# A change to a kernel

A Trainium2 kernel in raw Bass. Each change is traced through the code before it is run; then its result is given, and at the end why.

## The inputs

From the reference program:

~~~python
kernel_name = 'mk_vit_tower_cls_d2_tok_img768_r4_c0331a'
~~~

The reference program's inputs, by name, type and shape:

~~~text
x: float32 [4, 3, 64, 64]
cls_tok: float32 [1, 1, 192]
L0_tok_W0: float32 [64, 48]
L0_tok_b0: float32 [64]
L0_tok_W1: float32 [64, 192]
L0_tok_b1: float32 [64]
L0_tok_W2: float32 [64, 768]
L0_tok_b2: float32 [64]
L0_tok_Wf: float32 [192, 192]
L0_tok_bf: float32 [192]
L0_tok_idx0: int32 [4096]
L0_tok_idx1: int32 [1024]
L0_tok_idx2: int32 [256]
L0_attn_sc_token: float32 [1, 196, 192]
L0_attn_W_qkv: float32 [192, 576]
L0_attn_W_proj: float32 [192, 192]
L0_attn_b_proj: float32 [192]
L0_ffn_phi: float32 [192, 32, 32]
L0_ffn_scale: float32 [1]
L0_ffn_w1: float32 [32, 192, 768]
L0_ffn_b1: float32 [32, 768]
L0_ffn_w2: float32 [32, 768, 192]
L0_ffn_b2: float32 [32, 192]
L1_attn_w_in: float32 [576, 192]
L1_attn_b_in: float32 [576]
L1_attn_w_sf: float32 [576, 3]
L1_attn_b_sf: float32 [576]
L1_attn_h: float32 [48, 512]
L1_attn_norm_w: float32 [192]
L1_attn_w_out: float32 [192, 192]
L1_attn_b_out: float32 [192]
L1_ffn_router_w: float32 [192, 8]
L1_ffn_wi: float32 [8, 192, 768]
L1_ffn_wo: float32 [8, 768, 192]
~~~

## The kernel

This version passes the check below. Parts that the changes do not touch are left out, as marked.

~~~python
from contextlib import ExitStack
import concourse.bass as bass
from concourse import mybir
STAGES = 5
P = 128
B = 4
D = 192
DC = 2
DK = D // DC
NP_ = 256
JT = NP_ // P
TAIL = B * JT
NT = TAIL + 1
L = NP_ + 1
QUAD = 32
# ... lines 16 to 21 left out
AXX = mybir.AxisListType.X
ds = bass.ds
def bc(ap, axis, n):
    v = ap.unsqueeze(axis)
    return v.broadcast_to([*v.shape[:axis], n, *v.shape[axis + 1:]])
# ... lines 27 to 30 left out
        self.ps = ctx.enter_context(nc.psum_tensor("banks", [P, 8, 512], F32))
        self.ident = self.sb("ident", [P, P])
        self.h = self.sb("h", [P, NT, D])
        self.xn = self.sb("xn", [P, NT, D])
        self.xt = self.sb("xt", [DK, DC, NT * P])
# ... lines 36 to 40 left out
        self.ones = self.sb("ones", [P, P])
        self.s_half, self.s_ones = self.sem("half_ready"), self.sem("ones_ready")
        self.preload = []
        self.s_ident = self.sem("ident_loaded")
    def sb(self, name, shape, dt=F32, ctx=None):
        return (ctx or self.ctx).enter_context(self.nc.sbuf_tensor(name, shape, dt))
    def sem(self, name):
        s = self.nc.alloc_semaphore(name=name)
        if self.in_stage:
            self.stage_sems.append(s)
        return s
class Norm:
# ... lines 53 to 59 left out
        self.turned = k.sem(f"{tag}_norm_turned")
        self.xt_ready = k.sem(f"{tag}_norm_xt_ready")
# ... lines 62 to 78 left out
    def tensor(self, pe, src_ready=None):
        k = self.k
        src_ready = src_ready or self.normed
        for t in range(NT):
            pe.wait_ge(src_ready, t + 1)
            for c in range(DC):
                at = (t % 2) * 2 * P + c * P
# ... lines 86 to 88 left out
    def scalar(self, act):
        k = self.k
        for g in range((NT + 1) // 2):
            n = min(2, NT - 2 * g)
            act.wait_ge(self.turned, 2 * g + n)
            act.activation(
                k.xt[:, :, 2 * g * P:(2 * g + n) * P].rearrange("p c (t q) -> p t c q", t=n),
                k.ps[0:DK, g, 0:2 * n * P].rearrange("p (t c q) -> p t c q", t=n, c=DC),
                ACT.Copy).then_inc(self.xt_ready, 1)
NORM_BANKS = (NT + 1) // 2
# ... lines 99 to 102 left out
def stage_tok(k, a):
    nc, ps = k.nc, k.ps
    with ExitStack() as st:
        def sb(name, shape, dt=F32):
            return k.sb(name, shape, dt, st)
# ... lines 108 to 133 left out
        cls_in = k.sem("tok_cls_loaded")
# ... lines 135 to 144 left out
        with nc.Block() as block:
            @block.sync
            def _(sp):
# ... lines 148 to 150 left out
                sp.dma_start(k.ident[:, :], a["ident"]).then_inc(k.s_ident, 16)
# ... lines 152 to 161 left out
                for b in range(B):
                    sp.dma_start(k.h[QUAD * b:QUAD * b + 1, TAIL, :], a["cls"]).then_inc(cls_in, 16)
                for dst, src, loaded in k.preload:
                    sp.dma_start(dst, src).then_inc(loaded, 16)
                sp.wait_ge(cls_in, 16 * B)
            @block.gpsimd
            def _(pool):
                pool.memset(k.h[:, TAIL, :], 0.0).then_inc(cls_zero, 1)
                pool.memset(k.half[:, :], -0.5).then_inc(k.s_half, 1)
                pool.memset(k.ones[:, :], 1.0).then_inc(k.s_ones, 1)
# ... lines 172 to 185 left out
            def _(pe):
# ... lines 187 to 206 left out
                for b in range(B):
                    mm = pe.transpose(ps[0:96, 5, b * P:(b + 1) * P],
                                      g1b[:, b, :], k.ident[:, :])
# ... lines 210 to 220 left out
                for i in range(2):
                    pe.wait_ge(by0, i + 1)
                    for b in range(B):
                        mm = pe.transpose(ps[0:48, i, b * P:(b + 1) * P],
                                          g0b[:, i, b, :], k.ident[:, :])
# ... lines 226 to 232 left out
                for t in range(TAIL):
                    b, j = t // JT, t % JT
# ... lines 235 to 241 left out
            def _(act):
                for i in range(2):
                    act.wait_ge(tr2, i + 1)
                    act.activation(x2t[:, i, :, :].rearrange("p b q -> p (b q)"), ps[0:48, i, :],
                                   ACT.Copy).then_inc(xt2, 1)
                act.wait_ge(zm2, 1)
                for i in range(2):
                    act.activation(z2[:, 2 * i:2 * i + 2, :].rearrange("p b d -> p (b d)"),
                                   ps[0:16, 3 + i, 0:2 * D], ACT.Copy).then_inc(zr2, 1)
                act.wait_ge(zm1, 1)
                for i in range(2):
                    act.activation(z1[0:64, 2 * i:2 * i + 2, :].rearrange("p b d -> p (b d)"),
                                   ps[0:64, 6 + i, 0:2 * D], ACT.Copy).then_inc(zr1, 1)
                act.wait_ge(ym0, 2)
                act.activation(y0t[:, 512:1024], ps[0:E_TOK, 5, :], ACT.Identity,
                               bias=tb[:, 0:1]).then_inc(yr0[1], 1)
            @block.vector
            def _(dve):
                dve.wait_ge(ym2, 1)
                dve.tensor_scalar(y2t[:, :], ps[0:E_TOK, 2, 0:64], tb[:, 2:3], None,
                                  ALU.add).then_inc(yr2, 1)
# ... lines 263 to 269 left out
                dve.tensor_scalar(y1t[:, :], ps[0:E_TOK, 2, 256:512], tb[:, 1:2], None,
                                  ALU.add).then_inc(yr1, 1)
                for i in range(2):
                    dve.wait_ge(got0[i], 256)
                    dve.tensor_copy(g0b[:, i, :, :].rearrange("p b (g c) -> p b g c", c=3),
                                    g0[:, i, :, :].rearrange("p g (b c) -> p b g c", b=B)
                                    ).then_inc(by0, 1)
                for i in range(2):
                    dve.wait_ge(tr0, i + 1)
                    dve.tensor_copy(
                        x0t[:, :].rearrange("p (b j q) -> p b j q", b=B, j=2)[:, :, i, :],
                        ps[0:48, i, :].rearrange("p (b q) -> p b q", b=B)).then_inc(xt0, 1)
                dve.wait_ge(ym0, 1)
                dve.tensor_scalar(y0t[:, 0:512], ps[0:E_TOK, 2, :], tb[:, 0:1], None,
                                  ALU.add).then_inc(yr0[0], 1)
                for b in range(B):
                    dve.wait_ge(hm, JT * (b + 1))
                    dve.tensor_copy(k.h[:, JT * b:JT * b + JT, :].rearrange("p t d -> p (t d)"),
                                    ps[:, (3, 4, 6, 7)[b], 0:JT * D]).then_inc(hr, 1)
def store(k, out):
    stored = k.sem("out_stored")
    with k.nc.Block() as block:
        @block.sync
        def _(sp):
            for b in range(B):
                sp.dma_start(out[b, 1:L, :].rearrange("(j p) d -> p j d", p=P),
                             k.h[:, JT * b:JT * (b + 1), :]).then_inc(stored, 16)
                sp.dma_start(out[b, 0:1, :], k.h[QUAD * b:QUAD * b + 1, TAIL, :]).then_inc(stored, 16)
            sp.wait_ge(stored, 16 * 2 * B)
# ... lines 299 to 536 stand in the diff
    def rows(w):
        return w.reshape(DC, DK, -1).transpose(1, 0, 2)
    def quarters(w):
        o = np.zeros((D, HEADS, QUAD), w.dtype)
# ... lines 541 to 555 stand in the diff
ES = EX * SL
HID = 768
HJ = HID // P
R = P // SL
EC = EX // R
L2_TINY = 1e-24
def alloc_soft(k, a, st):
    k.w1 = [k.sb(f"soft_w1_{r}", [DK, DC, HID], F32, st) for r in range(R)]
    k.w2 = [k.sb(f"soft_w2_{r}", [P, HJ, D], F32, st) for r in range(R)]
    k.b1 = k.sb("soft_b1", [P, EX, HJ], F32, st)
    k.b2 = k.sb("soft_b2", [EX, D], F32, st)
    k.scale = k.sb("soft_scale", [DK, 1], F32, st)
    k.s_w = [k.sem(f"soft_w_loaded{r}") for r in range(R)]
    k.s_soft = k.sem("soft_small_loaded")
    k.preload += [(k.b1[:, :, :], a["sb1"], k.s_soft), (k.b2[:, :], a["sb2"], k.s_soft),
                  (k.scale[:, :], a["sscale"].broadcast_to([DK, 1]), k.s_soft)]
    for r in range(R):
        k.preload += [(k.w1[r][:, :, :], a["sw1"][r], k.s_w[r]), (k.w2[r][:, :, :], a["sw2"][r], k.s_w[r])]
def stage_soft(k, a):
    nc, ps = k.nc, k.ps
    with ExitStack() as st:
        slots = k.sb("slots", [DK, DC, EX, B * SL], F32, st)
        cwt = k.sb("combine_t", [P, EC, NT * P], F32, st)
        cst = k.sb("expert_share_t", [EX, NT * P], F32, st)
        soft_dispatch(k, a, slots, cwt, cst)
        soft_experts(k, a, slots, cwt, cst)
def soft_dispatch(k, a, slots, cwt, cst):
    nc, ps = k.nc, k.ps
    ORDER = [TAIL, *range(TAIL)]
    with ExitStack() as st:
        def sb(name, shape, dt=F32):
            return k.sb(name, shape, dt, st)
# ... lines 588 to 609 left out
        norm = Norm(k, "soft")
# ... lines 611 to 615 left out
        logit, me_r, ngm_r, sub, exped, f0_r = (
            k.sem(f"soft_{n}") for n in ("logits", "expert_max", "max", "shifted", "exp", "max_factor"))
        se_r, fs_r, zi_r, f_r, cs_r, dw_r, cw_r, g_r = (
            k.sem(f"soft_{n}") for n in ("sums", "weighted_sums", "zinv", "f", "share", "dw", "cw", "g"))
# ... lines 620 to 622 left out
        with nc.Block() as block:
# ... lines 624 to 627 left out
            def _(pool):
                pool.memset(half[:, :], -0.5).then_inc(half_r, 1)
                norm.gpsimd(pool)
# ... lines 631 to 635 left out
                for n, t in enumerate(ORDER):
# ... lines 637 to 641 left out
                    pool.tensor_tensor(cw[:, n % 2, :].rearrange("p (e s) -> p e s", e=EX),
                                       ex[:, n % 2, :].rearrange("p (e s) -> p e s", e=EX),
                                       bc(f[:, t, :], 2, SL), ALU.mult).then_inc(cw_r, 1)
            @block.tensor
            def _(pe):
                pe.wait_ge(sq_r, 2)
                for c in range(2):
                    for d in range(DC):
                        mm = pe.matmul(ps[0:DK, 5 + c, :], k.ones[0:DK, 0:DK],
# ... lines 651 to 654 left out
                pe.wait_ge(norm.xt_ready, NORM_BANKS)
# ... lines 656 to 664 left out
                def turn(n):
                    pe.wait_ge(cw_r, n + 1)
                    if n >= 1:
                        pe.wait_ge(cwt_r, 2 * n)
                    for e in range(EC):
                        mm = pe.transpose(ps[:, 4 + e // 4, (e % 4) * P:(e % 4 + 1) * P],
                                          cw[:, n % 2, e * P:(e + 1) * P], k.ident[:, :])
                    mm.then_inc(cw_t, 1)
                def slot_inputs(b):
                    pe.wait_ge(dw_r, 2 * b + 3)
                    for q in range(4):
# ... lines 676 to 684 left out
                        row = slice(QUAD * b, QUAD * b + 1)
# ... lines 686 to 701 left out
            def _(act):
# ... lines 703 to 705 left out
                for t in range(NT):
                    act.wait_ge(norm.normed, t + 1)
                    act.activation(dw[:, 0, 0:D], k.xn[:, t, :], ACT.Square,
                                   accum_out=ss[:, t:t + 1]).then_inc(ss_r, 1)
                    act.wait_ge(ss_r, t + 1)
                norm.scalar(act)
                for n in range(NT):
                    t = ORDER[n]
                    act.wait_ge(sub, n + 1)
                    act.activation(ex[:, n % 2, :], ex[:, n % 2, :], ACT.Exp).then_inc(exped, 1)
                    act.wait_ge(ngm_r, n + 1)
                    act.activation(f0[:, t, :], me[:, t, :], ACT.Exp,
                                   bias=ngm[:, t:t + 1]).then_inc(f0_r, 1)
                    act.wait_ge(cw_t, n + 1)
                    for c in range(2):
                        act.activation(cwt[:, 4 * c:4 * c + 4, t * P:(t + 1) * P],
                                       ps[:, 4 + c, :].rearrange("p (e q) -> p e q", e=4),
                                       ACT.Copy).then_inc(cwt_r, 1)
# ... lines 724 to 737 left out
            def _(dve):
# ... lines 739 to 754 left out
                def shift(n):
# ... lines 756 to 766 left out
                    dve.tensor_reduce(ngm[:, t:t + 1], me[:, t, :], AXX, ALU.max,
                                      negate=True).then_inc(ngm_r, 1)
# ... lines 769 to 794 left out
def soft_experts(k, a, slots, cwt, cst):
    nc, ps = k.nc, k.ps
    with ExitStack() as st:
# ... lines 798 to 803 left out
        with nc.Block() as block:
# ... lines 805 to 812 left out
            def _(pe):
# ... lines 814 to 847 left out
                for b in range(B):
                    at = TAIL * P + QUAD * b
# ... lines 850 to 854 left out
            def _(act):
                with act.Fori(0, EC) as i:
                    for r in range(R):
                        for j in range(HJ):
                            if j % 3 == 0:
                                act.wait_ge(l1, (i * R + r) * 2 + j // 3 + 1)
                            ins = act.activation(
                                hid[:, r % 2, j, :],
                                ps[:, 2 * (r % 2) + j // 3, (j % 3) * P:(j % 3 + 1) * P], ACT.Gelu,
                                bias=k.b1[:, ds(i * R + r, 1), j])
# ... lines 865 to 867 left out
            def _(dve):
# ... lines 869 to 876 left out
                for g in range(TAIL // 2):
                    dve.wait_ge(comb, 2 * g + 2)
                    hh = k.h[:, 2 * g:2 * g + 2, :].rearrange("p t d -> p (t d)")
                    dve.tensor_tensor(hh, hh, ps[:, g, 0:2 * D], ALU.add).then_inc(added, 1)
                for b in range(B):
                    dve.wait_ge(comb_c, b + 1)
                    hh = k.h[QUAD * b:QUAD * b + 1, TAIL, :]
# ... lines 884 to 909 left out
def hyena_inputs(k, a, xs):
    nc, ps = k.nc, k.ps
    with ExitStack() as st:
        def sb(name, shape, dt=F32):
            return k.sb(name, shape, dt, st)
# ... lines 915 to 923 left out
        norm = Norm(k, "hy")
# ... lines 925 to 928 left out
        with nc.Block() as block:
# ... lines 930 to 943 left out
            def _(pe):
                norm.tensor(pe)
                pe.wait_ge(w_in, 80)
                for b in range(B):
                    if b == 3:
                        pe.wait_ge(norm.xt_ready, NORM_BANKS)
                    for j in range(JT):
                        for d in range(DC):
                            at = (j * DC + d) * P
# ... lines 953 to 971 left out
                def turn(q):
                    pe.wait_ge(c2, q + 1)
                    if q >= 1:
                        pe.wait_ge(xr, 3 * q)
                    main, cls = (1, 0) if q < 2 else (0, NP_)
                    for j in range(JT):
                        for b in range(B):
                            mm = pe.transpose(ps[:, 6 + j, b * DK:(b + 1) * DK],
                                              uc[:, q % 2, b, main + j * P:main + (j + 1) * P],
                                              k.ident[0:DK, 0:DK])
                    for b in range(B):
                        mm = pe.matmul(ps[0:1, 3 * (q % 2) + 2, P + b * DK:P + (b + 1) * DK],
                                       uc[:, q % 2, b, cls:cls + 1], k.ident[0:DK, 0:DK], start=True, stop=True)
                    mm.then_inc(tm, 1)
# ... lines 986 to 992 left out
            def _(act):
# ... lines 994 to 1001 left out
                def bias(q):
                    u, main, cls = (uf, 3, 2) if q < 2 else (ub, 0, NP_)
# ... lines 1004 to 1030 left out
            def _(dve):
# ... lines 1032 to 1034 left out
                for q in range(UC):
# ... lines 1036 to 1039 left out
                    u, at = (uf, (0, 1, 2)) if q < 2 else (ub, (2, 1, 0))
# ... lines 1041 to 1048 left out
def hyena_mix(k, a, xs):
    nc, ps = k.nc, k.ps
    (x0, x0c), (x1, x1c), (xv, xvc) = xs
    GN = HG * B
    with ExitStack() as st:
        def sb(name, shape, dt=F32):
            return k.sb(name, shape, dt, st)
# ... lines 1056 to 1073 left out
        ms_r, mse_r, rms_r, yn_r, yn_t, yt_r, proj, h1, h2 = (
# ... lines 1075 to 1077 left out
        with nc.Block() as block:
# ... lines 1079 to 1114 left out
            def _(pe):
# ... lines 1116 to 1138 left out
                for t in range(NT):
                    pe.wait_ge(yn_r, t + 1)
                    for d in range(DC):
                        at = (t % 2) * 2 * P + d * P
# ... lines 1143 to 1238 left out
    nc, ps = k.nc, k.ps
    with ExitStack() as st:
        def sb(name, shape, dt=F32):
            return k.sb(name, shape, dt, st)
        rw = sb("router_w", [DK, DC, SE])
        tri = sb("before", [P, P])
# ... lines 1245 to 1250 left out
        zeros = sb("zeros", [P, D])
# ... lines 1252 to 1276 left out
        norm = Norm(k, "switch")
        c_in, zero, cleared = (k.sem(f"switch_{n}") for n in ("consts_loaded", "zeros_ready", "scratch_clear"))
# ... lines 1279 to 1591 left out
~~~

## The check

Each version is built for the chip and then run in the instruction-level simulator with its race detector on. The run must end, and the outputs must be finite and agree with the reference within bounds. A version can fail by a data race, a semaphore race, a deadlock, NaN or inf, wrong values, a read of memory that it has not written, or a refusal by the build. The simulator fills memory that was never written with NaN and refuses most reads of bytes that still belong to an earlier tile.

## Change 1, to the kernel above

~~~diff
--- before.py
+++ after.py
@@ -299,238 +299,381 @@
 HEADS = 12
 DH = D // HEADS
 HC = 3
+HG4 = 4
 SC = 196
 NK = L + SC
-KT = 4
-KR = -(-NK // KT)
-NKP = KT * KR
-STEPS = HEADS * JT + 1
+VW = QUAD
+K_TILES = ((0, P), (P, P), (2 * P, 99), (2 * P + 98, 99))
+V_ROWS = (P, P, 98, 99)
+CHUNKS = B * HC
+N_ATTN_W = 8 + B
 def alloc_attn(k, a, st):
     k.wq = k.sb("wq", [DK, DC, HC * P], F32, st)
     k.wk = k.sb("wk", [DK, DC, HC * P], F32, st)
     k.wv = k.sb("wv", [DK, DC, D], F32, st)
-    k.wp = k.sb("wp", [DK, DC, D], F32, st)
-    k.bp = k.sb("bp", [1, D], F32, st)
-    k.head_of_row = k.sb("head_of_row", [P, HC, HEADS], F32, st)
-    k.head_dims = k.sb("head_dims", [HEADS, D], F32, st)
-    k.xb = k.sb("xb", [DK, DC, NKP], F32, st)
+    k.wp = k.sb("wp", [P, HC, D], F32, st)
+    k.head_mask = k.sb("head_mask", [P, HC, QUAD], F32, st)
+    k.sum_of_row = k.sb("sum_of_row", [P, P], F32, st)
+    k.one_row = k.sb("one_row", [P, 1], F32, st)
+    k.sct = k.sb("sct", [DK, DC, SC], F32, st)
+    k.x2 = k.sb("x2", [DK, DC, B, 98], F32, st)
     k.s_attn_w = k.sem("attn_weights_loaded")
     k.preload += [(dst, a[n], k.s_attn_w) for dst, n in (
         (k.wq[:, :, :], "wq"), (k.wk[:, :, :], "wk"), (k.wv[:, :, :], "wv"), (k.wp[:, :, :], "wp"),
-        (k.bp[:, :], "bp"), (k.head_of_row[:, :, :], "head_of_row"),
-        (k.head_dims[:, :], "head_dims"), (k.xb[:, :, L:NKP], "sct"))]
+        (k.head_mask[:, :, :], "head_mask"), (k.sum_of_row[:, :], "sum_of_row"),
+        (k.one_row[:, :], "one_row"), (k.sct[:, :, :], "sct"))]
+    for b in range(B):
+        k.preload += [(k.x2[:, :, b, 1:98], a["sct"][:, :, 0:97], k.s_attn_w)]
 def stage_attn(k, a):
     nc, ps = k.nc, k.ps
     with ExitStack() as st:
         def sb(name, shape, dt=F32):
             return k.sb(name, shape, dt, st)
-        qt = sb("qt", [P, HC, L])
-        kt = sb("kt", [P, HC, NKP])
-        vt = sb("vt", [KR, KT, D])
-        qc = sb("qc", [P, HC, HEADS])
-        prob = sb("prob", [P, 3, NKP])
-        pt = sb("pt", [KR, 3, KT * P])
-        nmax = sb("nmax", [P, STEPS])
-        rsum = sb("rsum", [P, STEPS])
-        rinv = sb("rinv", [P, STEPS])
-        on = sb("on", [P, JT, D])
-        oc = sb("oc", [HEADS, D])
-        ot = sb("ot", [DK, JT, DC, P])
-        otc = sb("otc", [DK, DC, P])
+        xq = sb("xq", [DK, DC, B, L])
+        qt = sb("qt", [P, HC, B, L])
+        kt = sb("kt", [P, HC, B, NK])
+        vt = sb("vt", [P, 3 * B + 1, HEADS * VW])
+        qc = sb("qc", [P, HC, B, QUAD])
+        nmc = sb("nmc", [P, 1])
+        pcr = sb("pcr", [P, NK])
+        pct = sb("pct", [P, 4, P])
+        nm = sb("nm", [P, 2, JT, P])
+        qa = sb("qa", [P, 2, NP_])
+        pt = sb("pt", [P, 4, 2, 2, L])
+        oc = sb("oc", [P, 2, L])
+        rinv = sb("rinv", [P, 2, JT, HG4])
+        rwide = sb("rwide", [P, 2, JT, P])
+        ot = sb("ot", [P, 2, HC, NP_])
+        clso = sb("clso", [P, B, HC])
+        rcls = sb("rcls", [P, CHUNKS])
+        otc = sb("otc", [P, HC, P])
         norm = Norm(k, "attn")
-        xb_r = k.sem("attn_xb_ready")
-        zero = k.sem("attn_pads_zero")
-        q_m, k_m, v_m = (k.sem(f"attn_{n}_product") for n in "qkv")
-        q_r, k_r, v_r = (k.sem(f"attn_{n}_ready") for n in "qkv")
-        qc_r = k.sem("attn_cls_q_ready")
-        score, negmax, exped = (k.sem(f"attn_{n}") for n in ("scores", "negmax", "exp"))
-        turned, pt_r, pv = (k.sem(f"attn_{n}") for n in ("probs_turned", "pt_ready", "pv"))
-        rinv_r, on_r, on_t, ot_r = (k.sem(f"attn_{n}") for n in ("rinv", "out_scaled", "out_turned", "ot"))
-        otc_m, otc_r, proj, h_r = (k.sem(f"attn_{n}") for n in ("cls_turned", "cls_ot", "proj", "h_added"))
-        proj_c = k.sem("attn_cls_proj")
-        LAG = 2
+        zero, ones_r = k.sem("attn_pads_zero"), k.sem("attn_v_ones")
+        xq_r, x2_r = k.sem("attn_xq_ready"), k.sem("attn_x2_ready")
+        ksc_m, v3_m, ksc_r, v3_r = (k.sem(f"attn_{n}") for n in ("ksc", "v3", "ksc_ready", "v3_ready"))
+        q_m, k_m, v_m, v2_m = (k.sem(f"attn_{n}_product") for n in ("q", "k", "v", "v2"))
+        q_r, k_r, v_r, v2_r = (k.sem(f"attn_{n}_ready") for n in ("q", "k", "v", "v2"))
+        qc_r, sc_m, nmc_r, pcr_r, pct_m, pct_r = (
+            k.sem(f"attn_cls_{n}") for n in ("q", "scores", "negmax", "exp", "turned", "pt"))
+        score, maxed, mrow, qa_r = (k.sem(f"attn_{n}") for n in ("scores", "negmax", "max_rows", "q_less_max"))
+        scored_t, exped, cls_in, pv = (k.sem(f"attn_{n}") for n in ("scores_t", "exp", "cls_columns", "pv"))
+        oc_r, clso_r, sums_t, rinv_r, rwide_r, rinv_b, ot_r = (
+            k.sem(f"attn_{n}") for n in ("out_copied", "cls_out", "sums_turned", "rinv", "rinv_wide",
+                                         "rinv_spread", "ot"))
+        proj, h_r = k.sem("attn_proj"), k.sem("attn_h_added")
+        csum, rcls_r, otc_r, proj_c = (k.sem(f"attn_cls_{n}") for n in ("sums", "rinv", "ot", "proj"))
         with nc.Block() as block:
             @block.gpsimd
             def _(pool):
-                pool.memset(prob[:, :, NK:NKP], 0.0).then_inc(zero, 1)
+                pool.memset(vt[:, :, :], 0.0).then_inc(zero, 1)
+                pool.memset(nm[:, :, :, :], 0.0).then_inc(zero, 1)
                 pool.memset(otc[:, :, :], 0.0).then_inc(zero, 1)
+                pool.wait_ge(zero, 3)
+                pool.memset(vt[:, :, DH:HEADS * VW:VW], 1.0).then_inc(ones_r, 1)
                 norm.gpsimd(pool)
+                def widen(n):
+                    pool.wait_ge(rinv_r, n + 1)
+                    pool.tensor_copy(rwide[:, n % 2, :, :].rearrange("p j (g q) -> p j g q", g=HG4),
+                                     bc(rinv[:, n % 2, :, :], 3, QUAD)).then_inc(rwide_r, 1)
+                for n in range(CHUNKS):
+                    b, c = n // HC, n % HC
+                    for i in range(4):
+                        g, t = i // 2 * 2, i % 2 * 2
+                        s, kr = 4 * n + i, P if i % 2 == 0 else 99
+                        if s == 0:
+                            pool.wait_ge(pct_r, 2)
+                        if s >= 4:
+                            pool.wait_ge(pv, s - 3)
+                        at = QUAD * b + 4 * c + g
+                        pool.tensor_copy(pt[0:kr, s % 4, :, :, NP_],
+                                         pct[0:kr, t:t + 2, at:at + 2].rearrange("p t g -> p g t")
+                                         ).then_inc(cls_in, 1)
+                        if i == 0 and n >= 1:
+                            widen(n - 1)
+                    pool.wait_ge(oc_r, n + 1)
+                    pool.tensor_copy(clso[:, b, c:c + 1], oc[:, n % 2, NP_:L]).then_inc(clso_r, 1)
+                widen(CHUNKS - 1)
             @block.tensor
             def _(pe):
+                pe.wait_ge(k.s_attn_w, 16 * N_ATTN_W)
+                for c in range(HC):
+                    for d in range(DC):
+                        mm = pe.matmul(ps[:, 5 + c, 0:SC], k.wk[:, d, c * P:(c + 1) * P], k.sct[:, d, :],
+                                       start=d == 0, stop=d == DC - 1)
+                    mm.then_inc(ksc_m, 1)
+                for d in range(DC):
+                    mm = pe.matmul(ps[0:99, 5, 256:256 + D], k.sct[:, d, 97:SC], k.wv[:, d, :],
+                                   start=d == 0, stop=d == DC - 1)
+                mm.then_inc(v3_m, 1)
                 norm.tensor(pe)
-                pe.wait_ge(k.s_attn_w, 16 * 8)
-                pe.wait_ge(k.s_ones, 1)
-                pe.wait_ge(zero, 2)
-                pe.wait_ge(norm.xt_ready, NORM_BANKS)
-                with pe.Fori(0, B) as i:
-                    pe.wait_ge(xb_r, i * 2 + 2)
+                for b in range(B):
+                    if b == 0:
+                        pe.wait_ge(xq_r, NORM_BANKS)
+                        pe.wait_ge(x2_r, 1)
+                        pe.wait_ge(ksc_r, HC)
+                        pe.wait_ge(v3_r, 1)
                     for c in range(HC):
+                        if b > 0:
+                            pe.wait_ge(q_r, (b - 1) * HC + c + 1)
                         for d in range(DC):
-                            mm = pe.matmul(ps[:, c, 0:L], k.wq[:, d, c * P:(c + 1) * P],
-                                           k.xb[:, d, 0:L], start=d == 0, stop=d == DC - 1)
+                            mm = pe.matmul(ps[:, c, 0:L], k.wq[:, d, c * P:(c + 1) * P], xq[:, d, b, :],
+                                           start=d == 0, stop=d == DC - 1)
                         mm.then_inc(q_m, 1)
                     for c in range(HC):
+                        if b > 0:
+                            pe.wait_ge(k_r, (b - 1) * HC + c + 1)
                         for d in range(DC):
-                            mm = pe.matmul(ps[:, 3 + c, 0:NKP], k.wk[:, d, c * P:(c + 1) * P],
-                                           k.xb[:, d, :], start=d == 0, stop=d == DC - 1)
+                            mm = pe.matmul(ps[:, 3 + c, 0:L], k.wk[:, d, c * P:(c + 1) * P], xq[:, d, b, :],
+                                           start=d == 0, stop=d == DC - 1)
                         mm.then_inc(k_m, 1)
-                    for t in range(KT):
+                    if b > 0:
+                        pe.wait_ge(v_r, b)
+                    for t in range(JT):
                         for d in range(DC):
-                            mm = pe.matmul(ps[0:KR, 6 + t // 2, (t % 2) * D:(t % 2 + 1) * D],
-                                           k.xb[:, d, t * KR:(t + 1) * KR], k.wv[:, d, :],
-                                           start=d == 0, stop=d == DC - 1)
-                        mm.then_inc(v_m, 1)
-                    def scores(s):
-                        h, j = s // JT, s % JT
-                        c, g = h // 4, h % 4
-                        if s < 3:
-                            pe.wait_ge(q_r, i * HC + HC)
-                            pe.wait_ge(k_r, i * HC + HC)
-                        else:
-                            pe.wait_ge(exped, i * STEPS + s - 2)
-                        if s < STEPS - 1:
-                            row = slice(QUAD * g, QUAD * g + DH)
-                            pe.matmul(ps[:, s % 3, 0:NK], qt[row, c, j * P:(j + 1) * P],
-                                      kt[row, c, 0:NK], start=True, stop=True).then_inc(score, 1)
-                        else:
-                            pe.wait_ge(qc_r, i + 1)
-                            for c in range(HC):
-                                mm = pe.matmul(ps[0:HEADS, s % 3, 0:NK], qc[:, c, :], kt[:, c, 0:NK],
-                                               start=c == 0, stop=c == HC - 1)
-                            mm.then_inc(score, 1)
-                    def turn(s):
-                        pe.wait_ge(exped, i * STEPS + s + 1)
-                        if s >= 3:
-                            pe.wait_ge(pt_r, i * STEPS + s - 2)
-                        for t in range(KT):
-                            mm = pe.transpose(ps[0:KR, 3 + s % 3, t * P:(t + 1) * P],
-                                              prob[:, s % 3, t * KR:(t + 1) * KR], k.ident[:, :])
-                        mm.then_inc(turned, 1)
-                    def values(s):
-                        pe.wait_ge(pt_r, i * STEPS + s + 1)
-                        if s == 0:
-                            pe.wait_ge(v_r, i * 2 + 2)
-                        h, j = s // JT, s % JT
-                        for t in range(KT):
-                            if s < STEPS - 1:
-                                mm = pe.matmul(ps[:, 6 + j, h * DH:(h + 1) * DH],
-                                               pt[:, s % 3, t * P:(t + 1) * P],
-                                               vt[:, t, h * DH:(h + 1) * DH],
-                                               start=t == 0, stop=t == KT - 1)
-                            else:
-                                mm = pe.matmul(ps[0:HEADS, 6, 256:256 + D],
-                                               pt[:, s % 3, t * P:t * P + HEADS], vt[:, t, :],
-                                               start=t == 0, stop=t == KT - 1)
-                        mm.then_inc(pv, 1)
-                    for s in range(STEPS + LAG + 1):
-                        if s < STEPS:
-                            scores(s)
-                        if 0 <= s - LAG < STEPS:
-                            turn(s - LAG)
-                        if s - LAG - 1 >= 0:
-                            values(s - LAG - 1)
-                    pe.wait_ge(on_r, i * 3 + 3)
+                            mm = pe.matmul(ps[:, 6, t * D:(t + 1) * D], xq[:, d, b, t * P:(t + 1) * P],
+                                           k.wv[:, d, :], start=d == 0, stop=d == DC - 1)
+                    mm.then_inc(v_m, 1)
+                    if b > 0:
+                        pe.wait_ge(v2_r, b)
                     for d in range(DC):
-                        mm = pe.matmul(ps[0:DK, 4, d:d + 1], oc[:, d * DK:(d + 1) * DK],
-                                       k.ones[0:HEADS, 0:1], start=True, stop=True)
-                    mm.then_inc(otc_m, 1)
+                        mm = pe.matmul(ps[0:98, 7, 0:D], k.x2[:, d, b, :], k.wv[:, d, :],
+                                       start=d == 0, stop=d == DC - 1)
+                    mm.then_inc(v2_m, 1)
+                pe.wait_ge(q_r, HC * B)
+                pe.wait_ge(k_r, HC * B)
+                pe.wait_ge(v_r, B)
+                pe.wait_ge(v2_r, B)
+                pe.wait_ge(zero, 3)
+                pe.wait_ge(ones_r, 1)
+                def scores(n, i):
+                    b, c, j = n // HC, n % HC, i // 2
+                    if 4 * n + i >= 1:
+                        pe.wait_ge(maxed, 4 * n + i)
+                    for q in range(2):
+                        g = i % 2 * 2 + q
+                        row = slice(QUAD * g, QUAD * g + DH)
+                        mm = pe.matmul(ps[:, q, 0:NK], qt[row, c, b, j * P:(j + 1) * P], kt[row, c, b, :],
+                                       start=True, stop=True)
+                    mm.then_inc(score, 1)
+                def max_rows(n):
+                    pe.wait_ge(maxed, 4 * n + 4)
+                    if n >= 2:
+                        pe.wait_ge(ot_r, n - 1)
+                    if n >= 4 and n % HC == 1:
+                        pe.wait_ge(h_r, n // HC)
                     for j in range(JT):
-                        for d in range(DC):
-                            at = (j * DC + d) * P
-                            mm = pe.transpose(ps[0:DK, 3, at:at + P], on[:, j, d * DK:(d + 1) * DK],
-                                              k.ident[:, :])
-                    mm.then_inc(on_t, 1)
-                    pe.wait_ge(ot_r, i + 1)
+                        mm = pe.matmul(ps[:, 7, j * P:(j + 1) * P], nm[:, n % 2, j, :], k.ident[:, :],
+                                       start=True, stop=True)
+                    mm.then_inc(mrow, 1)
+                def scores_t(n, i):
+                    b, c, s = n // HC, n % HC, 4 * n + i
+                    if i == 0:
+                        pe.wait_ge(qa_r, n + 1)
+                    if s >= 2:
+                        pe.wait_ge(exped, s - 1)
+                    for u in range(2):
+                        at, kr = K_TILES[i % 2 * 2 + u]
+                        for q in range(2):
+                            g = i // 2 * 2 + q
+                            row = slice(QUAD * g, QUAD * g + DH + 1)
+                            mm = pe.matmul(ps[0:kr, 2 + s % 2 * 2 + q, u * NP_:(u + 1) * NP_],
+                                           kt[row, c, b, at:at + kr], qa[row, n % 2, :], start=True, stop=True)
+                    mm.then_inc(scored_t, 1)
+                def values(n, i):
+                    b, c, s = n // HC, n % HC, 4 * n + i
+                    pe.wait_ge(exped, s + 1)
+                    pe.wait_ge(cls_in, s + 1)
+                    if i == 0 and n >= 1:
+                        pe.wait_ge(oc_r, n)
+                    for u in range(2):
+                        t = i % 2 * 2 + u
+                        tile, vr = 3 * b + t if t < 3 else 3 * B, V_ROWS[t]
+                        for q in range(2):
+                            g = i // 2 * 2 + q
+                            at = (4 * c + g) * VW
+                            mm = pe.matmul(ps[QUAD * g:QUAD * (g + 1), 6, 0:L], vt[0:vr, tile, at:at + VW],
+                                           pt[0:vr, s % 4, q, u, :], start=t == 0, stop=t == 3)
+                    mm.then_inc(pv, 1)
+                def turn_sums(n):
+                    pe.wait_ge(oc_r, n + 1)
+                    if n + 1 < CHUNKS:
+                        pe.wait_ge(qa_r, n + 2)
+                    else:
+                        pe.wait_ge(ot_r, n)
                     for j in range(JT):
-                        out = ps[:, 5, j * D:(j + 1) * D]
-                        for d in range(DC):
-                            pe.matmul(out, ot[:, j, d, :], k.wp[:, d, :], start=d == 0, stop=False)
-                        mm = pe.matmul(out, k.ones[0:1, :], k.bp[:, :], start=False, stop=True)
+                        mm = pe.transpose(ps[:, 7, j * P:(j + 1) * P], oc[:, n % 2, j * P:(j + 1) * P],
+                                          k.ident[:, :])
+                    mm.then_inc(sums_t, 1)
+                def spread(n):
+                    pe.wait_ge(rwide_r, n + 1)
+                    for j in range(JT):
+                        mm = pe.matmul(ps[:, 7, NP_ + j * P:NP_ + (j + 1) * P], rwide[:, n % 2, j, :],
+                                       k.ident[:, :], start=True, stop=True)
+                    mm.then_inc(rinv_b, 1)
+                def project(b):
+                    pe.wait_ge(ot_r, HC * (b + 1))
+                    for j in range(JT):
+                        for c in range(HC):
+                            mm = pe.matmul(ps[:, 7, j * D:(j + 1) * D], ot[:, b % 2, c, j * P:(j + 1) * P],
+                                           k.wp[:, c, :], start=c == 0, stop=c == HC - 1)
                     mm.then_inc(proj, 1)
-                pe.wait_ge(otc_r, B)
-                out = ps[:, 4, 0:D]
-                for d in range(DC):
-                    pe.matmul(out, otc[:, d, :], k.wp[:, d, :], start=d == 0, stop=False)
-                pe.matmul(out, k.ones[0:1, :], k.bp[:, :], start=False, stop=True).then_inc(proj_c, 1)
+                pe.wait_ge(qc_r, 1)
+                for c in range(HC):
+                    for b in range(B):
+                        mm = pe.matmul(ps[QUAD * b:QUAD * (b + 1), 6, 0:NK], qc[:, c, b, :], kt[:, c, b, :],
+                                       start=c == 0, stop=c == HC - 1)
+                mm.then_inc(sc_m, 1)
+                for i in range(4):
+                    scores(0, i)
+                pe.wait_ge(pcr_r, 1)
+                for t in range(4):
+                    at, kr = K_TILES[t]
+                    mm = pe.transpose(ps[0:kr, 7, t * P:(t + 1) * P], pcr[:, at:at + kr], k.ident[:, :])
+                mm.then_inc(pct_m, 1)
+                pe.wait_ge(pct_r, 2)
+                max_rows(0)
+                for n in range(CHUNKS + 1):
+                    for i in range(4):
+                        if n + 1 < CHUNKS:
+                            scores(n + 1, i)
+                        if n < CHUNKS:
+                            scores_t(n, i)
+                        if i == 0 and n >= 1:
+                            turn_sums(n - 1)
+                        if i >= 1 and n < CHUNKS:
+                            values(n, i - 1)
+                        if i == 2 and n >= 1:
+                            spread(n - 1)
+                        if i == 3 and n >= 1 and n % HC == 0:
+                            project(n // HC - 1)
+                    if n + 1 < CHUNKS:
+                        max_rows(n + 1)
+                    if n < CHUNKS:
+                        values(n, 3)
+                pe.wait_ge(clso_r, CHUNKS)
+                pe.matmul(ps[:, 6, 0:CHUNKS], k.sum_of_row[:, :], clso[:, :, :].rearrange("p b c -> p (b c)"),
+                          start=True, stop=True).then_inc(csum, 1)
+                pe.wait_ge(otc_r, 1)
+                for c in range(HC):
+                    mm = pe.matmul(ps[:, 5, 0:D], otc[:, c, :], k.wp[:, c, :], start=c == 0, stop=c == HC - 1)
+                mm.then_inc(proj_c, 1)
             @block.scalar
             def _(act):
-                norm.scalar(act)
-                with act.Fori(0, B) as i:
+                act.wait_ge(k.s_attn_w, 16 * N_ATTN_W)
+                act.wait_ge(v3_m, 1)
+                for c in range(HC):
+                    act.wait_ge(ksc_m, c + 1)
+                    act.activation(kt[:, c, :, L:NK], bc(ps[:, 5 + c, 0:SC], 1, B), ACT.Identity,
+                                   bias=k.one_row[:, 0:1]).then_inc(ksc_r, 1)
+                act.wait_ge(ones_r, 1)
+                act.activation(vt[0:99, 3 * B, :].rearrange("p (h v) -> p h v", v=VW)[:, :, 0:DH],
+                               ps[0:99, 5, 256:256 + D].rearrange("p (h v) -> p h v", v=DH),
+                               ACT.Copy).then_inc(v3_r, 1)
+                for g in range(B):
+                    act.wait_ge(norm.turned, 2 * g + 2)
+                    act.activation(xq[:, :, g, 0:NP_].rearrange("p c (t q) -> p t c q", t=JT),
+                                   ps[0:DK, g, :].rearrange("p (t c q) -> p t c q", t=JT, c=DC),
+                                   ACT.Copy).then_inc(xq_r, 1)
+                act.wait_ge(norm.turned, NT)
+                cls = ps[0:DK, B, 0:2 * P].rearrange("p (c q) -> p c q", c=DC)[:, :, 0:P:QUAD]
+                act.activation(xq[:, :, :, NP_], cls, ACT.Copy).then_inc(xq_r, 1)
+                act.activation(k.x2[:, :, :, 0], cls, ACT.Copy).then_inc(x2_r, 1)
+                for b in range(B):
                     for c in range(HC):
-                        act.wait_ge(q_m, i * HC + c + 1)
-                        act.activation(qt[:, c, :], ps[:, c, 0:L], ACT.Copy,
+                        act.wait_ge(q_m, b * HC + c + 1)
+                        act.activation(qt[:, c, b, :], ps[:, c, 0:L], ACT.Copy,
                                        scale=DH ** -0.5).then_inc(q_r, 1)
-                    for t in range(2):
-                        act.wait_ge(v_m, i * KT + 2 * t + 2)
-                        act.activation(vt[:, 2 * t:2 * t + 2, :].rearrange("p t d -> p (t d)"),
-                                       ps[0:KR, 6 + t, 0:2 * D], ACT.Copy).then_inc(v_r, 1)
-                    for s in range(STEPS):
-                        n = P if s < STEPS - 1 else HEADS
-                        act.wait_ge(negmax, i * STEPS + s + 1)
-                        if s >= 3:
-                            act.wait_ge(turned, i * STEPS + s - 2)
-                        act.activation(prob[0:n, s % 3, 0:NK], ps[0:n, s % 3, 0:NK], ACT.Exp,
-                                       bias=nmax[0:n, s:s + 1],
-                                       accum_out=rsum[0:n, s:s + 1]).then_inc(exped, 1)
-                    act.wait_ge(on_t, i + 1)
-                    act.activation(ot[:, :, :, :].rearrange("p j c q -> p (j c q)"), ps[0:DK, 3, :],
-                                   ACT.Copy).then_inc(ot_r, 1)
+                    act.wait_ge(v_m, b + 1)
+                    act.activation(
+                        vt[:, 3 * b:3 * b + 2, :].rearrange("p t (h v) -> p t h v", v=VW)[:, :, :, 0:DH],
+                        ps[:, 6, 0:JT * D].rearrange("p (t h v) -> p t h v", t=JT, v=DH),
+                        ACT.Copy).then_inc(v_r, 1)
+                act.wait_ge(nmc_r, 1)
+                act.activation(pcr[:, :], ps[:, 6, 0:NK], ACT.Exp, bias=nmc[:, 0:1]).then_inc(pcr_r, 1)
+                act.wait_ge(pct_m, 1)
+                act.activation(pct[:, 0:2, :], ps[:, 7, 0:2 * P].rearrange("p (t q) -> p t q", t=2),
+                               ACT.Copy).then_inc(pct_r, 1)
+                act.activation(pct[0:99, 2:4, :], ps[0:99, 7, 2 * P:4 * P].rearrange("p (t q) -> p t q", t=2),
+                               ACT.Copy).then_inc(pct_r, 1)
+                for n in range(CHUNKS):
+                    for i in range(4):
+                        s, kr = 4 * n + i, P if i % 2 == 0 else 99
+                        act.wait_ge(scored_t, s + 1)
+                        if s >= 4:
+                            act.wait_ge(pv, s - 3)
+                        at = 2 + s % 2 * 2
+                        act.activation(pt[0:kr, s % 4, :, :, 0:NP_],
+                                       ps[0:kr, at:at + 2, :].rearrange("p g (t q) -> p g t q", t=2),
+                                       ACT.Exp).then_inc(exped, 1)
+                    act.wait_ge(pv, 4 * n + 4)
+                    if n >= 2:
+                        act.wait_ge(ot_r, n - 1)
+                        act.wait_ge(clso_r, n - 1)
+                    act.activation(oc[:, n % 2, :], ps[:, 6, 0:L], ACT.Copy).then_inc(oc_r, 1)
             @block.vector
             def _(dve):
                 norm.vector(dve)
-                dve.wait_ge(norm.xt_ready, NORM_BANKS)
-                dve.wait_ge(k.s_attn_w, 16 * 8)
-                dve.wait_ge(zero, 2)
-                with dve.Fori(0, B) as i:
-                    dve.tensor_copy(k.xb[:, :, 0:NP_], k.xt[:, :, ds(i * NP_, NP_)]).then_inc(xb_r, 1)
-                    dve.tensor_copy(k.xb[:, :, NP_:L],
-                                    k.xt[:, :, ds(i * QUAD + TAIL * P, 1)]).then_inc(xb_r, 1)
+                dve.wait_ge(k.s_attn_w, 16 * N_ATTN_W)
+                dve.wait_ge(zero, 3)
+                dve.wait_ge(ones_r, 1)
+                for b in range(B):
                     for c in range(HC):
-                        dve.wait_ge(k_m, i * HC + c + 1)
-                        dve.tensor_copy(kt[:, c, :], ps[:, 3 + c, 0:NKP]).then_inc(k_r, 1)
-                    dve.wait_ge(q_r, i * HC + HC)
-                    dve.tensor_tensor(qc[:, :, :], qt[:, :, NP_:L].broadcast_to([P, HC, HEADS]),
-                                      k.head_of_row[:, :, :], ALU.mult).then_inc(qc_r, 1)
-                    def copy(s):
-                        n = P if s < STEPS - 1 else HEADS
-                        dve.wait_ge(turned, i * STEPS + s + 1)
-                        if s >= 3:
-                            dve.wait_ge(pv, i * STEPS + s - 2)
-                        dve.tensor_copy(
-                            pt[:, s % 3, :].rearrange("p (t q) -> p t q", t=KT)[:, :, 0:n],
-                            ps[0:KR, 3 + s % 3, :].rearrange("p (t q) -> p t q", t=KT)[:, :, 0:n]
-                        ).then_inc(pt_r, 1)
-                    for s in range(STEPS + LAG):
-                        if s < STEPS:
-                            n = P if s < STEPS - 1 else HEADS
-                            dve.wait_ge(score, i * STEPS + s + 1)
-                            dve.tensor_reduce(nmax[0:n, s:s + 1], ps[0:n, s % 3, 0:NK], AXX, ALU.max,
-                                              negate=True).then_inc(negmax, 1)
-                        if s >= LAG:
-                            copy(s - LAG)
-                    dve.wait_ge(exped, i * STEPS + STEPS)
-                    dve.reciprocal(rinv[:, 0:STEPS - 1], rsum[:, 0:STEPS - 1]).then_inc(rinv_r, 1)
-                    dve.reciprocal(rinv[0:HEADS, STEPS - 1:STEPS],
-                                   rsum[0:HEADS, STEPS - 1:STEPS]).then_inc(rinv_r, 1)
-                    dve.wait_ge(rinv_r, i * 2 + 2)
-                    dve.wait_ge(pv, i * STEPS + STEPS)
-                    for j in range(JT):
-                        dve.tensor_tensor(
-                            on[:, j, :].rearrange("p (h d) -> p h d", h=HEADS),
-                            ps[:, 6 + j, 0:D].rearrange("p (h d) -> p h d", h=HEADS),
-                            bc(rinv[:, j:STEPS - 1:JT], 2, DH), ALU.mult).then_inc(on_r, 1)
-                    dve.scalar_tensor_tensor(oc[:, :], ps[0:HEADS, 6, 256:256 + D],
-                                             rinv[0:HEADS, STEPS - 1:STEPS], k.head_dims[:, :],
-                                             ALU.mult, ALU.mult).then_inc(on_r, 1)
-                    dve.wait_ge(otc_m, i + 1)
-                    dve.tensor_copy(otc[:, :, ds(i * QUAD, 1)],
-                                    ps[0:DK, 4, 0:DC].unsqueeze(2)).then_inc(otc_r, 1)
-                    dve.wait_ge(proj, i + 1)
-                    dve.tensor_tensor(k.h[:, ds(i * JT, JT), :], k.h[:, ds(i * JT, JT), :],
-                                      ps[:, 5, 0:JT * D].rearrange("p (j d) -> p j d", j=JT),
-                                      ALU.add).then_inc(h_r, 1)
+                        dve.wait_ge(k_m, b * HC + c + 1)
+                        dve.tensor_scalar(kt[:, c, b, 0:L], ps[:, 3 + c, 0:L], k.one_row[:, 0:1], None,
+                                          ALU.add).then_inc(k_r, 1)
+                    dve.wait_ge(v2_m, b + 1)
+                    dve.tensor_copy(
+                        vt[0:98, 3 * b + 2, :].rearrange("p (h v) -> p h v", v=VW)[:, :, 0:DH],
+                        ps[0:98, 7, 0:D].rearrange("p (h v) -> p h v", v=DH)).then_inc(v2_r, 1)
+                dve.wait_ge(q_r, HC * B)
+                dve.tensor_tensor(qc[:, :, :, :], bc(k.head_mask[:, :, :], 2, B),
+                                  bc(qt[:, :, :, NP_], 3, QUAD), ALU.mult).then_inc(qc_r, 1)
+                def negmax(n, i):
+                    s, j, p = 4 * n + i, i // 2, i % 2
+                    dve.wait_ge(score, s + 1)
+                    if n >= 2:
+                        dve.wait_ge(mrow, n - 1)
+                    at = QUAD * 2 * p + DH
+                    dve.tensor_reduce(nm[:, n % 2, j, at:at + QUAD + 1:QUAD], ps[:, 0:2, 0:NK], AXX, ALU.max,
+                                      negate=True).then_inc(maxed, 1)
+                def less_max(n):
+                    dve.wait_ge(mrow, n + 1)
+                    dve.tensor_tensor(qa[:, n % 2, :], qt[:, n % HC, n // HC, 0:NP_], ps[:, 7, 0:NP_],
+                                      ALU.add).then_inc(qa_r, 1)
+                dve.wait_ge(sc_m, 1)
+                dve.tensor_reduce(nmc[:, 0:1], ps[:, 6, 0:NK], AXX, ALU.max, negate=True).then_inc(nmc_r, 1)
+                for i in range(4):
+                    negmax(0, i)
+                less_max(0)
+                for n in range(CHUNKS + 1):
+                    for i in range(4):
+                        if n + 1 < CHUNKS:
+                            negmax(n + 1, i)
+                        if i == 0 and n >= 1:
+                            m = n - 1
+                            dve.wait_ge(sums_t, m + 1)
+                            sums = ps[:, 7, 0:NP_].rearrange("p (j g q) -> p j g q", j=JT, g=HG4)[:, :, :, DH]
+                            dve.reciprocal(rinv[:, m % 2, :, :], sums).then_inc(rinv_r, 1)
+                        if i == 2 and n >= 1:
+                            m = n - 1
+                            dve.wait_ge(rinv_b, m + 1)
+                            dve.tensor_tensor(ot[:, m // HC % 2, m % HC, :], oc[:, m % 2, 0:NP_],
+                                              ps[:, 7, NP_:2 * NP_], ALU.mult).then_inc(ot_r, 1)
+                        if i == 3 and n >= 1 and n % HC == 0:
+                            b = n // HC - 1
+                            dve.wait_ge(proj, b + 1)
+                            hh = k.h[:, b * JT:(b + 1) * JT, :]
+                            dve.tensor_tensor(hh, hh, ps[:, 7, 0:JT * D].rearrange("p (j d) -> p j d", j=JT),
+                                              ALU.add).then_inc(h_r, 1)
+                    if n + 1 < CHUNKS:
+                        less_max(n + 1)
+                dve.wait_ge(csum, 1)
+                dve.reciprocal(rcls[:, :], ps[:, 6, 0:CHUNKS]).then_inc(rcls_r, 1)
+                dve.wait_ge(rcls_r, 1)
+                dve.tensor_tensor(otc[:, :, 0:P:QUAD], clso[:, :, :].rearrange("p b c -> p c b"),
+                                  rcls[:, :].rearrange("p (b c) -> p c b", b=B), ALU.mult).then_inc(otc_r, 1)
                 dve.wait_ge(proj_c, 1)
-                dve.tensor_tensor(k.h[:, TAIL, :], k.h[:, TAIL, :], ps[:, 4, 0:D],
+                dve.tensor_tensor(k.h[:, TAIL, :], k.h[:, TAIL, :], ps[:, 5, 0:D],
                                   ALU.add).then_inc(h_r, 1)
 def layout_attn(i):
     import numpy as np
@@ -541,15 +684,20 @@
         o[:, :, :DH] = w.reshape(D, HEADS, DH)
         return rows(o.reshape(D, HC * P))
     w = i["L0_attn_W_qkv"]
-    sct = np.zeros((D, NKP - L), np.float32)
-    sct[:, :SC] = i["L0_attn_sc_token"][0].T
-    head = np.zeros((P, HC, HEADS), np.float32)
+    wp = np.zeros((HC, HG4, QUAD, D), np.float32)
+    wp[:, :, :DH] = i["L0_attn_W_proj"].reshape(HC, HG4, DH, D)
+    wp[0, 0, DH] = i["L0_attn_b_proj"]
+    mask = np.zeros((P, HC, QUAD), np.float32)
     for h in range(HEADS):
-        head[QUAD * (h % 4):QUAD * (h % 4) + DH, h // 4, h] = 1
+        mask[QUAD * (h % 4):QUAD * (h % 4) + DH, h // 4, h] = 1
+    row = np.arange(P)
+    sums = (row[:, None] == row[None, :] // QUAD * QUAD + DH).astype(np.float32)
     return {
         "wq": quarters(w[:, 0:D]), "wk": quarters(w[:, D:2 * D]), "wv": rows(w[:, 2 * D:]),
-        "wp": rows(i["L0_attn_W_proj"]), "bp": i["L0_attn_b_proj"].reshape(1, D), "sct": rows(sct),
-        "head_of_row": head, "head_dims": np.repeat(np.eye(HEADS, dtype=np.float32), DH, axis=1),
+        "wp": wp.reshape(HC, P, D).transpose(1, 0, 2),
+        "sct": rows(np.ascontiguousarray(i["L0_attn_sc_token"][0].T)),
+        "head_mask": mask, "sum_of_row": sums,
+        "one_row": (row % QUAD == DH).astype(np.float32).reshape(P, 1),
     }
 EX = 32
 SL = 32
~~~

### Trace

1. The diff, hunk by hunk.
- Constants and `alloc_attn`: `K_TILES`, `V_ROWS`, `CHUNKS` = 12, `N_ATTN_W` = 12; new `sct`, `x2`, `head_mask`, `sum_of_row`, `one_row`; 8 + 4 preload DMAs on `s_attn_w`.
- `stage_attn` buffers are new or reshaped, and many semaphores are new; `Fori` becomes Python loops.
- GpSimd: memsets of `vt`, `nm`, `otc`; copies into `pt`, `rwide`, `clso`.
- TensorE: prologue in banks 5 to 7; q, k, v in banks 0 to 7; `scores` in 0 and 1, `scores_t` in 2 to 5, `values` in 6; `max_rows`, `turn_sums`, `spread`, `project` all in 7.
- ScalarE: copies into `kt`, `vt`, `xq`, `x2`, `qt`, `pct`, `oc`; Exp into `pcr`, `pt`.
- VectorE: `kt`, `vt`, `qc`, `nm`, `qa`, `rinv`, `ot`, `h`, tail.
- `layout_attn`: bias folded into `wp[0, 0, DH]`.

2. Preload count. Twelve DMAs give 192 = `16 * N_ATTN_W`, and every engine that waits on it waits for the full value. The `x2` rows 1:98 are 97 elements, as is `a["sct"][:, :, 0:97]`. GpSimd's `ones_r` memset follows `pool.wait_ge(zero, 3)`.

3. Prologue, bank 5. Can the v3 matmul into `ps[0:99, 5, 256:448]` meet the read of `ps[:, 5, 0:SC]`? ScalarE starts with `act.wait_ge(v3_m, 1)`, so the read comes after. The ksc group in bank 5 is complete before v3's `start`. At b = 0 TensorE waits `xq_r` ≥ 5 (four copies plus the cls copy), `x2_r`, `ksc_r` ≥ 3 and `v3_r` before it reuses the banks. The norm's bank choice (lines 86 to 88) is left out.

4. q, k, v loop. Bank c is reused at b = 1 after `q_r` ≥ c + 1, bank 3 + c after `k_r`, bank 6 after `v_r` ≥ b, bank 7 after `v2_r` ≥ b. At b = 3, c = 2 the wait is 9 of 12 increments. Bank 6 holds two groups in sequence (t = 0 finishes before t = 1 starts), 384 columns.

5. Row tiles. `scores` and `scores_t` send rows at `QUAD * g` for q = 0, 1 to different banks. Consecutive calls: `scores(n, i)` waits `maxed` ≥ 4n + i, which implies the previous call's reduce has ended; `scores_t` alternates banks by `s % 2` and waits `exped` ≥ s − 1. `values` writes column tiles of bank 6 from row 0; each g has its own quadrant, start at t = 0, stop at t = 3. The Trainium skill, "PSUM — Partial Sum Buffer", states that groups in different quadrants of a bank are independent.

6. Values. `qa` = `qt` + transposed `nm`; `nm` column `QUAD * g + DH` becomes row 16 of head g, where `kt` holds 1 through `one_row`. The contraction over DH + 1 = 17 rows gives score − max. Keys: tile 2 covers 256..354, with `vr` = 98 using 256..353 (cls and sc 0..96, matching `x2`); tile 3 covers 354..452 = sc 97..195, matching `k.sct[:, d, 97:SC]`. `vt` column 16 is 1, so `oc` row 16 is the sum; after scaling it is 1 and picks up the bias in `wp[0, 0, DH]`. `pct[0:kr, t:t + 2]` with kr = 99 reads only rows ScalarE wrote. In `pcr`, rows 12..31 of each quadrant have score 0 and are finite.

7. Bank 7, across engines, TensorE order in trip n: `turn_sums(n-1)`, `spread(n-1)`, `project`, `max_rows(n+1)`.
- `max_rows(0)` follows `pct_r` ≥ 2.
- `turn_sums(0)` waits `qa_r` ≥ 2: `less_max(1)` has read the bank.
- `spread(0)` waits `rwide_r` ≥ 1, which follows `rinv_r` ≥ 1, the reciprocal's read.
- `max_rows(2)` waits `ot_r` ≥ 1.
- `project(0)` waits `ot_r` ≥ 3; `max_rows(4)` waits `h_r` ≥ 1; likewise n = 7, 10.
- Last trip: `turn_sums(11)` waits `ot_r` ≥ 11; `project(2)` ran in trip 9, long before. `project(3)` waits `ot_r` ≥ 12.

8. Rotating SBUF slots.
- `pt` slot s % 4: both writers wait `pv` ≥ s − 3, on disjoint columns (0:256 and 256).
- `qa` slot: `less_max(2)` waits `mrow` ≥ 3; `max_rows(2)` follows `scores_t(0, 3)` on TensorE, and the Trainium skill, "TensorE: Matmul & The Clock Gate", states that matmuls complete in program order.
- `nm` slot: `negmax(2, i)` waits `mrow` ≥ 1. The first write follows `zero` ≥ 3.
- `rwide` slot 0: `widen(2)` waits `rinv_r` ≥ 3, after `sums_t` ≥ 3, and `turn_sums(2)` follows `spread(0)`.
- `rinv` slot 0: reciprocal m = 2 waits `sums_t` ≥ 3, which follows `spread(0)` and so `rwide_r` ≥ 1.
- `oc` slot: the copy for n = 2 waits `ot_r` ≥ 1 and `clso_r` ≥ 1; `ot_r` ≥ 1 follows `rinv_b`, hence `turn_sums(0)`.
- `ot` slot b % 2: the write for m = 6 waits `rinv_b` ≥ 7, issued after `project(0)`.

9. Is there a cycle? Trip 1: `scores(2, 0)` needs `maxed` ≥ 8, done in trip 0. `turn_sums(0)` needs `oc_r` ≥ 1, after `values(0, 3)`. `values(1, 0)` needs `cls_in` ≥ 5, issued before `widen(0)`. `values(1, 1)` needs `cls_in` ≥ 6, after `widen(0)`, which needs the reciprocal, which needs `negmax(2, 0)` and `sums_t` ≥ 1; `scores(2, 0)` and `turn_sums(0)`, which feed them, are both earlier on TensorE. `scores(2, 3)` needs `negmax(2, 2)`, which VectorE issues before it waits on `rinv_b`. Every wait is met by earlier work.

10. Same-engine neighbours and first reads.
- Bank 6: `values(0, 0)` follows `pcr_r`. The cls scores follow `v_r` ≥ 4.
- `kt[..., L:NK]` is covered by `ksc_r` ≥ 3; `vt` copies on ScalarE follow `ones_r`.
- `qc` waits `q_r` ≥ 12; `less_max` follows it.
- The `ot` product reads `oc` after `rinv_b`, chained from `oc_r`.
- `rcls` has `dve.wait_ge(rcls_r, 1)`; `clso` is covered by `csum`.
- The tail matmul into bank 6 waits `clso_r` ≥ 12, after `oc_r` ≥ 12. Bank 5's last Exp (s = 47) precedes `pv` 48.
- The adds into `k.h` come after norm reads by way of `normed`; those lines are left out.

11. Operands. GpSimd touches only SBUF. VectorE instructions take at most one PSUM input. Outputs are at most 512 columns. A single matmul starts at partition 96 for g = 3, as a 32-row tile, one of the four legal positions. SBUF grows: `kt` 21.7 KB, `vt` 20 KB, `pt` 16.4 KB, `qt` 12.3 KB, `xq` 8.2 KB, about 100 KB with the rest of the stage. The persistent total cannot be formed: lines 36 to 40 and the `alloc_soft` lifetime are left out.

12. Weighing. No race, cycle or unwritten read was found in the printed lines. The riskiest new access is `max_rows(n)` writing bank 7 after VectorE's reads of `spread` and `project` results; `pe.wait_ge(ot_r, n - 1)` and `pe.wait_ge(h_r, n // HC)` close it. The open risk is SBUF space at build. The version should pass.

Verdict before the run: it passes the check (chance of passing: 73 in 100).

### Result

The version passed the check. It also gave the right result on a Trainium2 chip.

## Why change 1 passed

A near version failed with a data race:

~~~text
PsumBankConflict: PSUM bank conflict (core 0): Activation READ(banks) and the earlier PE WRITE(banks) both use PSUM bank 5, partitions 0-31, and nothing orders them: the earlier instruction is PE instruction #80 and engine Activation is only synchronized with PE instructions through #74.
Prior Instruction I-555 :  PE Matmult out=[dt.float32@banks_set+2816:[[4096, 99], [1, 192]]] in=[dt.float32@wv_set+192:[[384, 96], [1, 192]], dt.float32@sct_set+293:[[392, 96], [1, 99]]] start_tensor_calc=False stop_tensor_calc=True tile_size=(128, 128) tile_position=(0, 0)  update:S[attn_v3]++1
[cut]
~~~

From that version to this one:

~~~diff
--- before.py
+++ after.py
@@ -497,7 +497,8 @@
                 def turn_sums(n):
                     pe.wait_ge(oc_r, n + 1)
-                    pe.wait_ge(qa_r, min(n + 2, CHUNKS))
-                    if n % HC == 0 and n >= HC:
-                        pe.wait_ge(h_r, n // HC)
+                    if n + 1 < CHUNKS:
+                        pe.wait_ge(qa_r, n + 2)
+                    else:
+                        pe.wait_ge(ot_r, n)
                     for j in range(JT):
                         mm = pe.transpose(ps[:, 7, j * P:(j + 1) * P], oc[:, n % 2, j * P:(j + 1) * P],
@@ -560,9 +561,9 @@
             def _(act):
                 act.wait_ge(k.s_attn_w, 16 * N_ATTN_W)
+                act.wait_ge(v3_m, 1)
                 for c in range(HC):
                     act.wait_ge(ksc_m, c + 1)
                     act.activation(kt[:, c, :, L:NK], bc(ps[:, 5 + c, 0:SC], 1, B), ACT.Identity,
                                    bias=k.one_row[:, 0:1]).then_inc(ksc_r, 1)
-                act.wait_ge(v3_m, 1)
                 act.wait_ge(ones_r, 1)
                 act.activation(vt[0:99, 3 * B, :].rearrange("p (h v) -> p h v", v=VW)[:, :, 0:DH],
~~~

The easiest break is PSUM bank 5 in the prologue. TensorE issues the c = 0 `ksc_m` group into `ps[:, 5 + c, 0:SC]`, then the v3 group into `ps[0:99, 5, 256:256 + D]` with no wait. ScalarE reads columns 0:196 of that bank. The columns are disjoint from 256:448, but the bank and partitions 0-31 are shared.

The message states the deciding rule: an Activation read and a PE write in one bank and quadrant need an order. The Trainium skill, "PSUM — Partial Sum Buffer", agrees and reports a collision error even on disjoint columns. The near version on a chip: not run.

In the near version `act.wait_ge(v3_m, 1)` stood after the copy loop, so only `ksc_m` ≥ 1 guarded the bank 5 read. That fits "only synchronized with PE instructions through #74": four more ksc matmuls and two v3 matmuls lead to #80. The message names that write: I-555, 99 partitions, 192 columns, offset 2816 = 5 × 512 + 256, updating `attn_v3`. The message is cut before it names the reader; in the printed code the `kt[:, c, :, L:NK]` copy at c = 0 is the only ScalarE read of bank 5 in this stage that stood before the `v3_m` wait. The other hunk, in `turn_sums`, changes waits that guard bank 7, which the message does not name.

Here the wait precedes the loop, and `v3_m` is incremented on the last v3 matmul, so the read starts after the write ends.

The trace in hindsight. Step 3 decided it: it asked whether v3's write meets the bank 5 read and closed it with `act.wait_ge(v3_m, 1)`. Step 12 ranked bank 7 as riskiest; the near version failed in bank 5.

Step 7: "`project(2)` ran in trip 9, long before" holds. `max_rows` runs only while `n + 1 < CHUNKS`; `project(2)` needs n = 9 and `turn_sums(11)` needs n = 12, so the trip numbers hold. The closing order is `h_r` ≥ 3 at `max_rows(10)`, which the step lists.

Step 3 (the norm's banks), step 10 (the `k.h` adds) and step 11 (the SBUF total) rested on left-out lines. The pass settles the space doubt and those orders. Step 11's "A single matmul starts at partition 96" is wrong as a count: `scores` and `scores_t` read from partition 96 and `values` writes from it at g = 3 in every chunk, and the cls scores write from it at b = 3.

To carry over. Where TensorE writes a second group, with no wait for the reader, into other columns of a PSUM bank that ScalarE or VectorE reads, check that the reader's wait covers the last such write into that bank and quadrant, not only the group it reads. Disjoint columns do not separate the two accesses.
